# A change to a kernel

A Trainium2 kernel in raw Bass. Each change is traced through the code before it is run; then its result is given, and at the end why.

## The inputs

From the reference program:

~~~python
kernel_name = 'mk_flamingo_gated_d4_seqx_r8_a27d3c'
~~~

The reference program's inputs, by name, type and shape:

~~~text
x: float32 [32, 128, 128]
ctx_1024: float32 [32, 128, 128]
mask_BxSxS2_ff0: float32 [32, 128, 128]
mask_BxS2_ik0: int32 [32, 128]
g_xattn: float32 [4]
g_ffn: float32 [4]
L0_xattn_wq: float32 [128, 128]
L0_xattn_bq: float32 [128]
L0_xattn_wk: float32 [128, 128]
L0_xattn_bk: float32 [128]
L0_xattn_wv: float32 [128, 128]
L0_xattn_bv: float32 [128]
L0_xattn_wo: float32 [128, 128]
L0_xattn_bo: float32 [128]
L0_ffn_w1: float32 [512, 128]
L0_ffn_w2: float32 [128, 512]
L1_ffn_w_gate: float32 [512, 128]
L1_ffn_w_up: float32 [512, 128]
L1_ffn_w_down: float32 [128, 512]
L2_xattn_w_q: float32 [128, 128]
L2_xattn_w_kv: float32 [128, 16]
L2_xattn_w_concat: float32 [128, 128]
L2_ffn_switch_w: float32 [128, 8]
L2_ffn_switch_b: float32 [8]
L2_ffn_w1: float32 [8, 128, 512]
L2_ffn_b1: float32 [8, 512]
L2_ffn_w2: float32 [8, 512, 128]
L2_ffn_b2: float32 [8, 128]
L3_xattn_WQ: float32 [128, 128]
L3_xattn_WK: float32 [128, 128]
L3_xattn_WV: float32 [128, 128]
L3_xattn_WO: float32 [128, 128]
L3_ffn_W_exp: float32 [128, 512]
L3_ffn_b_exp: float32 [512]
L3_ffn_up_weights: float32 [9, 256, 2, 2]
L3_ffn_up_bias: float32 [512]
L3_ffn_down_weights: float32 [9, 256, 2, 2]
L3_ffn_W_con: float32 [512, 128]
L3_ffn_b_con: float32 [128]
L3_ffn_down_bias: float32 [128]
~~~

## The kernel

This version passes the check below. Parts that the changes do not touch are left out, as marked.

~~~python
from contextlib import ExitStack
import concourse.bass as bass
from concourse import mybir
ALU = mybir.AluOpType
ACT = mybir.ActivationFunctionType
AX = mybir.AxisListType
F32 = mybir.dt.float32
BF16 = mybir.dt.bfloat16
F16 = mybir.dt.float16
I32 = mybir.dt.int32
P = 128
NT = 32
NH, DH = 16, 8
NG, HG = 4, 4
NPART = 3
HR = 32
QT = 4
NQ = NT // QT
NP = NT // 2
HID = 512
# ... lines 21 to 23 left out
NT_PART = NT // PARTS
# ... lines 25 to 27 left out
RW = P + 1
# ... lines 29 to 36 left out
ROUTE_RING = 16
# ... lines 38 to 44 left out
SCORE_SCALE = DH ** -0.5
# ... lines 46 to 48 left out
ORDER = ["L0", "F0", "L1", "F1", "L2", "F2", "L3", "F3"]
def gated_layers(nc, A, out, q_scratch, v_scratch, o_scratch, slot_in, slot_out):
    phases = ORDER[:ORDER.index(LAST_PHASE) + 1]
    ctx = ExitStack()
    with ctx:
# ... lines 54 to 58 left out
        bank = [bank_pair[i // 2][:, i % 2, :] for i in range(8)]
        x = sb("x", [P, NT * P])
        context = sb("context", [P, NT * P])
        contextT = sb("contextT", [P, NT * P])
        k_one = sb("k_one", [P, 2, HG, QT * P])
        shared = k_one[:, :, :, :].rearrange("p b i f -> p (b i f)")
# ... lines 65 to 72 left out
        ident_bf = sb("ident_bf", [P, P], BF16)
        ident_half = sb("ident_half", [P, P], F16)
        ones = sb("ones", [P, P])
# ... lines 76 to 81 stand in the diff
        l0_T = sb("l0_T", [P, 4, P])
        bq_row = sb("bq_row", [P, P])
        bv_row = sb("bv_row", [P, P])
# ... lines 85 to 96 left out
        l2_wkv = sb("l2_wkv", [P, 2, P])
# ... lines 98 to 106 left out
        weight_ring = context[:, 0:WEIGHT_RING * (HID + BW)].rearrange("p (n f) -> p n f", f=HID + BW)
# ... lines 108 to 113 left out
        returned = (k_one[:, 0, :, :].rearrange("p i f -> p (i f)"), context[:, 0:NT_PART * P])
        keep_home = [ap.rearrange("r (t b c) -> r t b c", b=HG, c=HR)
# ... lines 116 to 124 left out
        ident_blocks = sb("ident_blocks", [P, HR])
        ident_blocks_bf = sb("ident_blocks_bf", [P, HR], BF16)
# ... lines 127 to 141 left out
        q_one = sb("q_one", [P, 2, HG, QT * P])
        mask_f = q_one[0:NT, 0, 0:2, :].rearrange("t i f -> t (i f)")
        column_no = probs_space[:, 0:HG * P].rearrange("p (b k) -> p b k", k=P)
        slot_hid = probs_space[:, 2 * HID:4 * HID].rearrange("p (b f) -> p b f", b=2)
# ... lines 146 to 151 stand in the diff
        hid2 = hid_space[:, 2 * HID:4 * HID].rearrange("p (b f) -> p b f", b=2)
        xn_ahead = q_one[:, 1, 0:2, :].rearrange("p n (j d) -> p n j d", d=P)
        xnT_ahead = q_one[:, 1, 2:4, :]
# ... lines 155 to 157 left out
        head_of = sb("head_of", [P, NH])
        one_head = sb("one_head", [P, HG])
        max_row = sb("max_row", [P, HG])
        VALS = 2 * QT
        VW = 32
        vals = sb("vals", [P, VALS, NH, VW])
        o_heads_space = sb("o_heads", [P, 4 * P])
        nmax = sb("nmax", [P, 2, 2, NH])
# ... lines 166 to 169 left out
        o_inv = sb("o_inv", [P, NH])
# ... lines 171 to 178 left out
        bit_gate = q_one[:, 1, 0:2, :].rearrange("p n f -> p (n f)").rearrange("p (n f) -> p n f", f=HID)
# ... lines 180 to 182 left out
        at = ROUTE_RING * RW
        ring = late[:, 0:at].rearrange("p (n d) -> p n d", d=RW)
        off_max = sb("off_max", [P, NT, NE])
        logits = late[:, at:at + 2 * QT * NE].rearrange("p (b t e) -> p b t e", b=2, e=NE)
        route_a = late[:, at + 64:at + 96].rearrange("p (t e) -> p t e", e=NE)
        ranks = late[:, at + 96:at + 224].rearrange("p (b n t e) -> p b n t e", b=2, n=2, e=NE)
        starts = late[:, at + 224:at + 224 + (QT + 1) * NE].rearrange("p (t e) -> p t e", e=NE)
        dest = late[:, at + 264:at + 328].rearrange("p (b t e) -> p b t e", b=2, e=NE)
        quad_m = late[:, at + 328:at + 332]
        at += 344
        slot_of, slot_w = (late[0:1, at + i * NS_PART * (NE - 1):at + (i + 1) * NS_PART * (NE - 1)]
# ... lines 194 to 202 left out
        earlier = sb("earlier", [P, P], BF16)
        slot_space = q_one[:, 1, :, :].rearrange("p i f -> p (i f)")
# ... lines 205 to 220 left out
        def shared_name(name):
            phase, _, signal = name.partition("_")
            if phase in ("a", "L1", "F3") and signal in ("xn", "xt", "xe"):
                return "tile_" + signal, {"a": 0, "L1": NQ, "F3": NQ + NT}[phase]
# ... lines 225 to 230 left out
            if name in ("a_qp", "F3_hp"):
                return "tile_proj", (phase == "F3") * 2 * NQ
# ... lines 233 to 235 left out
        def S(name):
            name = shared_name(name)[0]
            if name not in s:
                s[name] = sem(name)
            return s[name]
# ... lines 241 to 258 left out
        def tile_of(buf, t):
            return buf[:, bass.ds(t * P, P)]
        def column(buf, t):
            return buf[:, bass.ds(t, 1)]
        def over_blocks(ap, n):
            return ap.unsqueeze(1).broadcast_to([ap.shape[0], n, ap.shape[1]])
        ATT = {"L0": dict(number=0, gate=0, lag=5), "L2": dict(number=1, gate=2, lag=2),
               "L3": dict(number=2, gate=3, lag=2)}
        SPLIT_BY_POOL = ("L0", "L3")
        X_LEAD = 10
        NORMS = {"F0": 0, "L1": NT, "F1": 2 * NT, "L2": 3 * NT, "L3": 4 * NT, "F3": 5 * NT}
# ... lines 270 to 278 left out
        def first_of(quad_no):
            return quad_no % (NQ // PARTS) == 0
# ... lines 281 to 286 left out
        def iterations(layer):
            return range(-1 - PROJECT if layer == "L0" else -X_LEAD, NT + (R_ROW - QT + 1 if layer == "L2" else ATT[layer]["lag"]))
        def quad_done(t, after):
            return (t - after) // QT if (t - after) % QT == 0 and 0 <= (t - after) // QT < NQ else None
        def quad(t, lead):
            return (t + lead) // QT if (t + lead) % QT == 0 and 0 <= t + lead < NT else None
        def past(eng, name, n):
            if n > 0:
                eng.wait_ge(S(name), n)
        def xt_bank(layer, u):
            return bank[5 if layer == "F0" and u < 3 else 6]
        def rows_in(slot):
            way, n = slot % WAYS, slot // WAYS
            return (f"q_out_slot_in{way}" if way < 2 else f"st_v_slot_in{way - 2}"), 16 * (NQ // 2 + n)
        def weights_in(slot):
            way, n = slot % WAYS, slot // WAYS
            return ((f"L0_oo_slot_w{way}", 16 * (NT // 2 + n)) if way < 2 else
                    (f"L0_v_slot_w{way - 2}", 16 * (NQ // 2 + n)))
        def rows_out(slot):
            return f"G_back{slot % OUT_RING}", 16 * (slot // OUT_RING)
        def bit_pairs(layer):
# ... lines 308 to 313 stand in the diff
        def _(sp):
            tok = "b s d -> s b d"
            def layer0_weight(i, name):
                sp.dma_start(l0_nat[:, i, :], A[name]).then_inc(S("w_l0"), 16)
            def chunk_load(c):
# ... lines 319 to 326 left out
                sp.dma_start(context[:, columns].rearrange("p (b d) -> p b d", d=P),
# ... lines 328 to 331 left out
            def row(name):
                return A[name].unsqueeze(0).broadcast_to([P, A[name].shape[0]])
            def later_weights():
                sp.dma_start(l2_wq[:, :], A["L2_xattn_w_q"]).then_inc(S("w_att"), 16)
                for i in range(2):
                    sp.dma_start(l2_wkv[:, i, :].rearrange("p (h d) -> p h d", d=DH),
                                 A["L2_xattn_w_kv"][:, i * DH:(i + 1) * DH].unsqueeze(1).broadcast_to([P, NH, DH])
# ... lines 339 to 348 left out
                sp.dma_start(up_row[:, :], A["L3_ffn_up_bias"].unsqueeze(0)).then_inc(S("w_f3"), 16)
                sp.dma_start(mask_nat[:, :], A["mask_BxS2_ik0"]).then_inc(S("keep_in"), 16)
            def l0_rows():
                for t in iterations("L0"):
                    u = t - 2
                    if live(u):
                        wait(sp, "t_on", u + 1)
                        sp.dma_start(o_scratch[u].rearrange("h i d -> i h d"),
                                     o_tok[:, u % 2, :].rearrange("i (h d) -> i h d", d=DH)
# ... lines 358 to 369 left out
                    if c is not None:
                        past(sp, "t_xt", c - 1)
                        sp.wait_ge(S(f"q_out_slot_in{c % 2}"), 16 * (c // 2 + 1))
                        sp.dma_start(row_quads[c % 2].rearrange("i j (h d) -> i (j h) d", d=DH),
# ... lines 374 to 376 left out
                    if c is not None:
                        past(sp, "t_pv", 2 * (QT * c - QT))
                        sp.wait_ge(S(f"st_v_slot_in{c % 2}"), 16 * (c // 2 + 1))
                        sp.dma_start(vals[:, c % 2 * QT:c % 2 * QT + QT, :, 0:DH].rearrange("k j h d -> k (j h) d"),
# ... lines 381 to 383 left out
                    if live(c, NQ):
# ... lines 385 to 405 left out
            if "F2" in phases:
                for first, last, of in ((0, NE, slice(0, NE)), (NE, NE + 1, slice(NE - 1, NE))):
                    table = expert_w[first:last]
                    sp.dma_start(table[:, :, 0:HID], A["L2_ffn_w1"][of]).then_inc(S("w_table"), 16)
                    sp.dma_start(table[:, :, HID + NC:HID + BW],
                                 A["L2_ffn_b2"][of].unsqueeze(1).broadcast_to([last - first, P, P])
# ... lines 412 to 421 left out
            if "L2" in phases:
# ... lines 423 to 465 left out
            def store(t, p):
                u = t - 1
                if live(u):
                    wait(sp, done, u + 1 + before)
                    sp.dma_start(out[bass.ds(u, 1)].rearrange("u s d -> (u s) d"),
                                 tile_of(x, u)).then_inc(S("stored"), 16)
# ... lines 472 to 474 left out
        def _(pool):
# ... lines 476 to 517 left out
            def norm_of(first, n, keep_scale=False):
                at, mean2, diff2 = slice(first, first + n), twice_mean[:, 0:n], spread[:, 0:n]
# ... lines 520 to 540 left out
            pool.wait_ge(S("a_xn"), NQ)
# ... lines 542 to 599 left out
            def down_begins():
                for i in range(2):
                    pool.wait_ge(S(f"q_out_slot_in{i}"), 16 * NQ // 2)
# ... lines 603 to 686 left out
            if "F2" in phases:
                def norm_of_quad(c):
# ... lines 689 to 691 left out
                    for w in range(QT * c, QT * c + QT):
                        pool.tensor_scalar(ring[:, w % ROUTE_RING, 0:P], tile_of(x, w), rstd[:, w:w + 1], shift[:, w:w + 1],
                                           ALU.mult, ALU.add).then_inc(S("R_xn"), 1)
                def rows_of_quad(c):
                    pool.wait_ge(S("R_cnt"), c + 1)
                    first = starts_0[:, c // (NQ // PARTS), :] if first_of(c) else starts[:, QT, :]
# ... lines 698 to 702 left out
                    if first_of(c + 1):
                        link(pool.tensor_copy(ends[:, c // (NQ // PARTS), :], starts[:, QT, :]))
# ... lines 705 to 717 left out
                for c in range(NQ):
                    norm_of_quad(c)
                    if 1 <= c < NQ - 1:
                        rows_of_quad(c - 1)
                        scatter(c - 1)
                for s_no in range(NS):
# ... lines 724 to 729 left out
                    if s_no == 3:
                        rows_of_quad(NQ - 2)
                    elif s_no == 5:
                        scatter(NQ - 2)
                    elif s_no == 7:
                        rows_of_quad(NQ - 1)
                    elif s_no == 9:
                        scatter(NQ - 1)
                    elif s_no == 11:
                        pool.wait_ge(S("t_pv"), 2 * 2 * NT)
                        pool.iota(column_no, [[-HR, HG], [1, P]], base=0, channel_multiplier=0,
# ... lines 741 to 754 left out
        def _(act):
            def row(name):
                return A[name].unsqueeze(0).broadcast_to([P, A[name].shape[0]])
# ... lines 758 to 765 left out
            def project(c):
                n = c + 1
                if live(n, NQ):
                    act.wait_ge(S("a_norm"), chunk_of(n) + 1)
                    past(act, "a_xt", n - 1)
                    for j in range(QT):
                        u = QT * n + j
                        m = act.activation(xn_ahead[:, n % 2, j, :], tile_of(x, u), ACT.Identity,
                                           bias=shift[:, u:u + 1], scale=rstd[:, u:u + 1])
                    m.then_inc(S("a_xn"), 1)
                if live(c, NQ):
                    act.wait_ge(S("a_xt"), c + 1)
                    past(act, "a_qp", 2 * (c - 1))
                    act.activation(xnT_ahead[:, c % 2, :], bank[c % 2], ACT.Copy).then_inc(S("a_xe"), 1)
                    if c < NQ // 2:
                        act.activation(contextT[:, QT * P * c:QT * P * (c + 1)], bank[2 + c % 2], ACT.Copy
                                       ).then_inc(S("a_ctxT"), 1)
            def attention(layer):
                number, own, lag = ATT[layer]["number"], layer != "L0", ATT[layer]["lag"]
                tiles, quads = number * NT, number * NQ
                own_quads = quads - NQ
                if not own:
                    act.wait_ge(S("one_head"), 1)
                def quad_bank(c):
                    return bank[2] if layer == "L2" and c == 0 else bank[5]
                def exponentials(u, g):
                    act.wait_ge(S("t_s2"), 2 * (tiles + u) + g + 1)
                    past(act, "t_pv", 2 * (tiles + u - 1) + g + 1)
                    act.activation(probs[:, 2 * g:2 * g + 2, :, :].rearrange("k g i q -> k (g i q)"),
                                   bank_pair[1][:, :, :].rearrange("k g f -> k (g f)"),
                                   ACT.Exp).then_inc(S("t_ex"), 1)
                def one_head_keys(c, i):
                    if i == 0:
# ... lines 799 to 806 stand in the diff
                    act.wait_ge(S("t_qa"), quads + c + 1)
                    act.activation(q_one[:, c % 2, i, :], q_all[:, c % 2, :], ACT.Copy, scale=one_head[:, i:i + 1]
                                   ).then_inc(S("t_q23" if i >= 2 else "t_q01"), 1)
                def iteration(t):
                    c = quad(t, 5)
                    if c is not None:
                        past(act, "t_s1", 2 * (tiles + QT * (c - 1)))
                        act.wait_ge(S("t_qp" if own else "t_xt"), (own_quads if own else 0) + c + 1)
# ... lines 815 to 833 stand in the diff
                        one_head_keys(quad(t, 3), 2)
                    if live(t):
                        exponentials(t, 0)
                    u = t - 1
                    if live(u):
                        act.wait_ge(S("t_pv"), 2 * (tiles + u) + 2)
                        past(act, "t_ut", tiles + u - 1)
                        act.activation(o_heads[:, u % 2, :], bank[4][:, 0:2 * P], ACT.Copy).then_inc(S("t_ue"), 1)
                    u, w = t - lag, t - R_XT
                    if layer == "L2" and live(w):
                        act.wait_ge(S("R_xt"), w + 1)
                    if live(u):
                        act.wait_ge(S("t_ot"), tiles + u + 1)
                        past(act, "t_yp", tiles + u - 1)
                        act.activation(oT[:, u % 2, :], bank[7][:, 0:P], ACT.Copy).then_inc(S("t_oe"), 1)
                    if layer == "L2" and live(w):
                        past(act, "R_lp", w - 1)
                        act.activation(xnT[:, w % 2, :], bank[7][:, 2 * P:3 * P], ACT.Copy).then_inc(S("R_xe"), 1)
                    c = quad(t, 6)
                    if own and c is not None:
                        act.wait_ge(S("t_xt"), quads + c + 1)
                        past(act, "t_qp", own_quads + c)
                        act.activation(xnT_quad[:, :], quad_bank(c), ACT.Copy).then_inc(S("t_xe"), 1)
                    u = t + X_LEAD
                    if own and live(u):
                        past(act, "t_xt", quads + u // QT)
                        act.wait_ge(S("norms"), NORMS[layer] + u + 1)
                        act.activation(xn_quad[:, u % QT, :], x[:, u * P:(u + 1) * P], ACT.Identity,
                                       bias=shift[:, u:u + 1], scale=rstd[:, u:u + 1]).then_inc(S("t_xn"), 1)
                    if quad(t, 4) is not None and (own or t > -3):
                        one_head_keys(quad(t, 4), 1)
                    if quad(t, 3) is not None and (own or t > -3):
                        one_head_keys(quad(t, 3), 3)
                    if layer in SPLIT_BY_POOL and quad(t, 2) is not None:
                        one_head_queries(quad(t, 2), 0)
                    if quad(t, 2) is not None:
                        one_head_queries(quad(t, 2), 2)
                    if layer in SPLIT_BY_POOL and quad(t, 1) is not None:
                        one_head_queries(quad(t, 1), 1)
                    if quad(t, 1) is not None:
# ... lines 874 to 879 left out
            def bit_ffn(layer, gated, steps, next_iteration=None):
                pairs = bit_pairs(layer)
                for j in steps:
                    u = j + 3
                    if live(u, NP):
                        for r in range(2):
                            act.wait_ge(S("bit_hp"), 2 * (pairs + u) + r + 1)
                            if gated:
                                past(act, "bit_hm", 2 * (u - 1) + r + 1)
                                g = act.activation(bit_gate[:, r, :], bank[2 * r], ACT.Silu,
                                                   scale=small[:, u % 2, 12 + r:13 + r])
                            else:
                                past(act, "bit_ht", pairs + u - 1)
                                g = act.activation(bit_hid[:, 2 * (u % 2) + r, :], bank[2 * (u % 2) + r], ACT.Gelu,
                                                   scale=small[:, u % 2, 12 + r:13 + r])
                            g.then_inc(S("bit_ge"), 1)
                    u = j + 5
                    if live(u, NP):
                        past(act, "bit_qx", pairs + u - 1)
                        act.wait_ge(S("norms"), NORMS[layer] + 2 * u + 2)
                        for n in (2 * u, 2 * u + 1):
                            m = act.activation(xn_quad[:, n % 4, :], tile_of(x, n), ACT.Identity,
                                               bias=shift[:, n:n + 1], scale=rstd[:, n:n + 1])
                        m.then_inc(S("bit_xn"), 1)
                    u = j + 4
                    if live(u, NP):
                        act.wait_ge(S("bit_xt"), pairs + u + 1)
# ... lines 907 to 912 stand in the diff
                        past(act, "bit_yp", pairs + v - 1)
                        act.activation(bit_hidT[:, v % 2, :], bank[4 + v % 2].bitcast(F16)[:, 0:2 * HID], ACT.Copy,
                                       bias=-HALF_ZERO).then_inc(S("bit_he"), 1)
                    if next_iteration is not None and j in SCALAR_BETWEEN:
                        if j == min(SCALAR_BETWEEN):
                            act.wait_ge(S("bit_qx"), 2 * NP)
# ... lines 919 to 922 left out
            iteration = attention("L0")
            for t in iterations("L0"):
# ... lines 925 to 927 left out
                if "F0" in phases and t > NT:
                    bit_ffn("F0", False, range(t - NT - 6, t - NT - 5) if t < NT + 4 else range(-2, NP))
            if "L1" in phases:
                load_table(ACT.Exp)
                def l1(t, p):
                    if live(t + 3):
                        wait(act, "L1_xt", t + 4)
                        wait(act, "L1_sp", t + 2)
                        act.activation(xnT[:, 1 - p, :], bank[1 - p][:, 0:P], ACT.Copy).then_inc(S("L1_xe"), 1)
# ... lines 937 to 943 left out
                    if live(t):
                        wait(act, "L1_tp", t + 1)
                        wait(act, "L1_pv", t - 1)
                        act.activation(oT[:, p, :], bank[4 + p][:, 0:P], ACT.Copy).then_inc(S("L1_te"), 1)
                each_tile(act, l1, lead=3)
            if "F1" in phases:
                iteration = attention("L2")
                load_table(ACT.Silu)
                bit_ffn("F1", True, range(-5, NP), iteration)
                load_table(ACT.Exp)
            if "L2" in phases:
                for t in range(-2, NT + 2):
                    iteration(t)
            if "F2" in phases:
                last_iteration = attention("L3")
                def routing_weights(part):
                    at = slice(part * NT_PART, (part + 1) * NT_PART)
                    act.wait_ge(S("R_hot"), (part + 1) * NQ // PARTS)
                    act.activation(off_max[:, at, :], off_max[:, at, :], ACT.Exp).then_inc(S("R_exp"), 1)
                routing_weights(0)
                load_table(ACT.Gelu_apprx_tanh)
                act.wait_ge(S("t_pv"), 2 * 2 * NT)
                for t in range(-2, NS):
# ... lines 967 to 970 left out
                    if live(t + 2, NS):
                        act.wait_ge(S("G_xt"), t + 3)
                        past(act, "G_hp", t + 1)
                        act.activation(slot_xT[:, t % 2, :], bank[2 + t % 2][:, 0:P], ACT.Copy
# ... lines 975 to 982 left out
            if "L3" in phases:
                act.wait_ge(S("masks"), 1)
                act.wait_ge(S("G_yp"), NS)
                for t in range(-2, iterations("L3").stop):
# ... lines 987 to 991 left out
            if "F3" in phases:
                def f3(t, p):
                    if live(t + 2):
                        wait(act, "F3_xt", t + 3)
                        wait(act, "F3_hp", t + 1)
                        act.activation(xnT[:, p, :], bank[4 + p][:, 0:P], ACT.Copy).then_inc(S("F3_xe"), 1)
# ... lines 998 to 1008 left out
        def _(pe):
            pe.wait_ge(S("pool_set"), SET_IDENT)
            def fill_wait(n, b=7):
                for _ in range(n):
                    pe.matmul(bank[b], ones_bf[:, :], over_blocks(ones_bf[:, :], HG), start=True, stop=True)
# ... lines 1014 to 1017 left out
            def project(c):
                n = c + 1
                if live(n, NQ):
# ... lines 1021 to 1026 left out
                    for j in range(QT):
                        m = pe.transpose(bank[2 + n % 2][:, j * P:(j + 1) * P], tile_of(context, QT * n + j), ident[:, :])
                    m.then_inc(S("a_xt"), 1)
                if live(c, NQ):
# ... lines 1031 to 1038 left out
                    for j in range(QT):
                        m = pe.matmul(bank[7][:, j * P:(j + 1) * P], tile_of(contextT, QT * c + j),
                                      l0_T[:, 2, :], start=True, stop=True)
                    m.then_inc(S("a_qp"), 1)
                if c == 0:
                    for j in range(QT):
                        m = pe.matmul(bank[6][:, j * P:(j + 1) * P], tile_of(contextT, j), l0_T[:, 1, :],
                                      start=True, stop=True)
                    m.then_inc(S("t_kp"), 1)
            def attention(layer):
                number, own = ATT[layer]["number"], layer != "L0"
                lag, masked = ATT[layer]["lag"], layer == "L3"
                tiles, quads = number * NT, number * NQ
                own_tiles, own_quads = tiles - NT, quads - NQ
# ... lines 1053 to 1056 left out
                def quad_bank(c):
                    return bank[2] if layer == "L2" and c == 0 else bank[5]
                wq, wk, wv, wo = {
                    "L0": (None, l0_T[:, 1, :], None, l0_T[:, 3, :]),
                    "L2": (l2_wq[:, :], l2_wkv[:, 0, :], l2_wkv[:, 1, :], l2_wo[:, :]),
                    "L3": (l3_wq[:, :], l3_wkv[:, 0, :], l3_wkv[:, 1, :], l3_wo[:, :])}[layer]
                def group(buf, u, g):
# ... lines 1064 to 1069 stand in the diff
                        pe.wait_ge(S("t_q01"), 2 * (quads + u // QT + 1))
                        past(pe, "t_ex", 2 * (tiles + u) + g)
                    if live(v):
                        pe.wait_ge(S("t_qa"), quads + v // QT + 1)
                        pe.wait_ge(S("t_k1"), HG * (quads + v // QT + 1))
                        past(pe, "t_mx", 2 * (tiles + v) + (1 - f))
                    if masked:
                        for b in range(HG):
                            at = slice(HR * b, HR * b + HR)
                            for s in range(2):
                                if live(u):
                                    rows = slice(HR * (2 * g + s), HR * (2 * g + s) + HR)
                                    pe.matmul(bank[2 + s].rearrange("k (i q) -> k i q", i=HG)[:, :, at],
                                              future_rep[rows, b, :], over_blocks(keep_rep(rows, u, b), HG),
                                              start=b == 0, stop=False)
                                if live(v):
                                    rows = slice(HR * (2 * f + s), HR * (2 * f + s) + HR)
                                    pe.matmul(bank[s].rearrange("q (i k) -> q i k", i=HG)[:, :, at],
                                              past_rep[rows, b, :], over_blocks(ident_blocks_bf[rows, :], HG),
# ... lines 1089 to 1095 stand in the diff
                                          start=not masked, stop=True)
                            if s == 1:
                                m.then_inc(S("t_s1"), 1)
                    if live(v) and not live(u) and v < 2:
                        fill_wait(3 + 2 * (v == 1 and f == 0), 3)
                    if live(u):
                        pe.wait_ge(S("t_nm"), tiles + u + 1)
                        for s in range(2):
                            first = HR * (2 * g + s)
# ... lines 1105 to 1108 left out
                        if 2 * u + g < 2:
                            fill_wait(3)
                def weighted_values(u, g):
                    pe.wait_ge(S("t_ex"), 2 * (tiles + u) + g + 1)
# ... lines 1113 to 1119 stand in the diff
                    for s in range(2):
                        for j in range(HG):
                            first = VW * (2 * HG * g + 2 * j + s) - VW // 2 * s
                            m = pe.matmul(bank[4][32 * j:32 * j + 32, g * P:(g + 1) * P], v[:, first:first + VW],
                                          probs[:, 2 * g + j // 2, j % 2 * 2 + s, :], start=(g == 0 and s == 0), stop=(g == 1 and s == 1))
                    m.then_inc(S("t_pv"), 1)
                def done(n):
                    return tiles + max(0, min(n, NT))
                def iteration(t):
                    u, w = t - lag, t - R_XT
# ... lines 1130 to 1135 stand in the diff
                        pe.wait_ge(S("stats"), NT * 5)
                    if masked and t == -2:
                        pe.wait_ge(S("masks"), 1)
                        pe.wait_ge(S("G_ge"), NS)
                        pe.wait_ge(S("G_yo"), NS)
                    if not own and t == -2:
                        pe.wait_ge(S("a_qv"), 2 * NQ)
# ... lines 1143 to 1147 left out
                    if layer == "L2":
# ... lines 1149 to 1169 left out
                    if not own and t == CON_AT:
                        pe.wait_ge(S("w_con"), 16)
                        pe.wait_ge(S("t_kn"), quads + (t + 4) // QT + 1)
# ... lines 1173 to 1175 left out
                    if not own and t == CON_AT + 1:
                        pe.wait_ge(S("con_T"), 1)
                    c = quad(t, 6)
# ... lines 1179 to 1194 stand in the diff
                                      start=True, stop=True).then_inc(S("t_kp"), 1)
                        else:
                            pe.wait_ge(S("a_ctxT"), c + 1)
                            for j in range(QT):
                                m = pe.matmul(bank[5][:, j * P:(j + 1) * P], tile_of(contextT, QT * c + j), wk,
                                              start=True, stop=True)
                            m.then_inc(S("t_kp"), 1)
# ... lines 1202 to 1228 left out
                    if layer == "L2" and c is not None:
# ... lines 1230 to 1233 left out
                        m.then_inc(S("R_rank"), 1)
                    c = quad(t, 6)
                    if own and c is not None:
# ... lines 1237 to 1250 stand in the diff
            def quantised_weights(layer, gated):
                for i in (0, 1, 2):
                    if i == 1 and not gated:
# ... lines 1254 to 1256 left out
                    for c in range(NC):
                        m = pe.transpose(bank[i][:, :].bitcast(BF16)[:, c * P:(c + 1) * P],
                                         quant_bf[:, i, c * P:(c + 1) * P] if gated else
                                         quant_bf0[:, i // 2, c * P:(c + 1) * P], ident_bf[:, :])
                    m.then_inc(S("wqT"), 1)
                pe.wait_ge(S("wqT_out"), 2 if not gated else 5)
            def bit_ffn(layer, gated, steps, next_iteration=None):
                pairs = bit_pairs(layer)
                for j in steps:
                    u = j + 3
                    if live(u, NP):
                        pe.wait_ge(S("bit_xe"), pairs + u + 1)
                        for r in range(2):
                            xT = xqT_bf[:, u % 2, r * P:(r + 1) * P]
                            if gated:
# ... lines 1272 to 1279 left out
                    if live(v, NP):
                        pe.wait_ge(S("bit_he"), pairs + v + 1)
                        past(pe, "bit_res", 2 * (pairs + v))
                        for r in range(2):
                            for c in range(NC):
                                at = r * HID + c * P
                                m = pe.matmul(bank[7][:, r * P:(r + 1) * P], bit_hidT[:, v % 2, at:at + P],
                                              ffn_wT[:, 2, c * P:(c + 1) * P], start=(c == 0), stop=(c == NC - 1))
                        m.then_inc(S("bit_yp"), 1)
                    u = j + 4
# ... lines 1290 to 1295 stand in the diff
                        m.then_inc(S("bit_xt"), 1)
                    v = j + 2
                    if live(v, NP):
                        pe.wait_ge(S("bit_hq"), pairs + v + 1)
                        past(pe, "bit_he", pairs + v - 1)
                        for r in range(2):
                            for c in range(NC):
                                at = r * HID + c * P
                                m = pe.transpose(bank[4 + v % 2].bitcast(F16)[:, at:at + P],
# ... lines 1305 to 1307 left out
                    if next_iteration is not None and j in TENSOR_BETWEEN:
                        for t in TENSOR_BETWEEN[j]:
                            next_iteration(t)
            iteration = attention("L0")
            for t in iterations("L0"):
# ... lines 1313 to 1316 left out
                if "F0" in phases and t > NT:
                    bit_ffn("F0", False, range(t - NT - 5, t - NT - 4) if t < NT + 4 else range(-1, NP))
            if "L1" in phases:
                def l1(t, p):
# ... lines 1321 to 1324 left out
                    if live(t + 2):
                        wait(pe, "L1_xe", t + 3)
                        wait(pe, "L1_sm", t + 1)
                        pe.matmul(bank[2 + p][:, 0:P], xnT[:, p, :], tile_of(contextT, t + 2), start=True,
# ... lines 1329 to 1333 left out
                    if live(t - 1):
                        wait(pe, "L1_te", t)
                        wait(pe, "L1_res", t - 2)
                        pe.matmul(bank[7 - p][:, 0:P], oT[:, 1 - p, :], tile_of(context, t - 1), start=True,
                                  stop=True).then_inc(S("L1_pv"), 1)
                each_tile(pe, l1, lead=3)
            if "F1" in phases:
                pe.wait_ge(S("L1_res"), NT)
                quantised_weights("F1", True)
                iteration = attention("L2")
                bit_ffn("F1", True, range(-4, NP), iteration)
            if "L2" in phases:
                for t in range(-2, NT + 2):
                    iteration(t)
                    if t >= NT:
                        pe.wait_ge(S("t_mx"), 2 * 2 * NT)
# ... lines 1350 to 1356 stand in the diff
                    if t == NS_PART:
                        pe.wait_ge(S("R_slots"), 2)
                    if 0 <= t < NS:
                        expert[t] = pe.value_load(expert_int[0:1, t:t + 1], min_val=0, max_val=NE - 1)
                def last_weights():
                    pe.wait_ge(S("mask_f"), 1)
                    pe.wait_ge(S("R_cnt"), NQ)
# ... lines 1364 to 1371 left out
                for t in range(-2, NS + 1):
# ... lines 1373 to 1378 left out
                    if t == -2:
                        fill_wait(6, 0)
# ... lines 1381 to 1411 left out
            if "L3" in phases:
                for t in range(-2, iterations("L3").stop):
                    last_iteration(t)
            if "F3" in phases:
                pe.wait_ge(S("t_mx"), 2 * 3 * NT)
                pe.wait_ge(S("bf_step"), 12 * STAGES)
                fill_wait(6)
# ... lines 1419 to 1451 left out
        def _(dve):
# ... lines 1453 to 1464 left out
            def tile_stats(u):
# ... lines 1466 to 1468 left out
                dve.bn_stats(stats[:, bass.ds(u, 1), :].rearrange("p u s -> p (u s)"), tile_of(x, u)
                             ).then_inc(S("stats"), 1)
            def normed(dst, u, name):
                wait(dve, "norms", NORMS[name.partition("_")[0]] + u + 1)
                dve.tensor_scalar(dst, tile_of(x, u), column(rstd, u), column(shift, u), ALU.mult,
# ... lines 1474 to 1477 left out
            link(dve.tensor_reduce(head_of[:, :], ident[:, :].rearrange("p (h d) -> p h d", d=DH), AX.X, ALU.add))
# ... lines 1479 to 1483 left out
            dve.sem_inc(S("one_head"), 1)
# ... lines 1485 to 1495 left out
            def project(c):
# ... lines 1497 to 1509 left out
                if c == 0:
                    dve.wait_ge(S("t_kp"), 1)
                    dve.tensor_tensor(k_all[:, 0, :].rearrange("p (j d) -> p j d", d=P),
                                      bank[6].rearrange("p (j d) -> p j d", d=P), over_blocks(bk_row[:, :], QT),
                                      ALU.add).then_inc(S("t_kn"), 1)
                    chunk_stats(3)
            def attention(layer):
                number, own = ATT[layer]["number"], layer != "L0"
                lag, gate = ATT[layer]["lag"], ATT[layer]["gate"]
                tiles, quads = number * NT, number * NQ
# ... lines 1520 to 1525 left out
                def one_head_queries(c, i):
                    if i == 0:
                        past(dve, "t_s2", 2 * (tiles + QT * (c - 1)))
                        dve.wait_ge(S("t_qa"), quads + c + 1)
# ... lines 1530 to 1533 left out
                def iteration(t):
# ... lines 1535 to 1540 left out
                    if not own and c is not None and c > 0:
                        past(dve, "t_s2", 2 * (tiles + QT * (c - 1)))
                        dve.wait_ge(S("t_kp"), quads + c + 1)
                        dve.tensor_tensor(k_all[:, c % 2, :].rearrange("p (j d) -> p j d", d=P),
                                          bank[5].rearrange("p (j d) -> p j d", d=P), over_blocks(bk_row[:, :], QT),
                                          ALU.add).then_inc(S("t_kn"), 1)
# ... lines 1547 to 1576 left out
                    if live(t - 1):
# ... lines 1578 to 1580 left out
                        dve.reciprocal(o_inv[:, :], sums[:, :, DH]).then_inc(S("t_inv"), 1)
# ... lines 1582 to 1636 left out
            def mask_rows():
# ... lines 1638 to 1640 left out
                dve.tensor_copy(mask_f[:, P:(1 + HG) * P].rearrange("t (b n j) -> t b n j", b=HG, j=HR),
                                mask_f[:, 0:P].rearrange("t (b j) -> t b j", j=HR).unsqueeze(2)
                                .broadcast_to([NT, HG, HG, HR])).then_inc(S("mask_f"), 1)
# ... lines 1644 to 1667 left out
            def bit_ffn(layer, gated, steps):
                pairs = bit_pairs(layer)
                for j in steps:
                    u, v = j + 4, j + 2
                    a, b = live(u, NP), live(v, NP)
                    top, whole, inv, scale = (small[:, j % 2, i:i + 4] for i in (0, 4, 8, 12))
# ... lines 1674 to 1776 left out
            def slot_table(part, step):
                of_part = slice(part * NS_PART, (part + 1) * NS_PART)
                local = slot_no[0:1, 0:NS_PART]
                if step == 0:
                    dve.wait_ge(S("R_start"), (part + 1) * NQ // PARTS)
# ... lines 1782 to 1813 left out
            if "F2" in phases:
                def gates_of(part):
                    at = slice(part * NT_PART, (part + 1) * NT_PART)
# ... lines 1817 to 1848 left out
                def add_returned(first, last):
                    part = first // NT_PART
                    for t in range(first, last):
                        at = (t - part * NT_PART) * P
# ... lines 1853 to 1937 left out
~~~

## The check

Each version is built for the chip and then run in the instruction-level simulator with its race detector on. The run must end, and the outputs must be finite and agree with the reference within bounds. A version can fail by a data race, a semaphore race, a deadlock, NaN or inf, wrong values, a read of memory that it has not written, or a refusal by the build. The simulator fills memory that was never written with NaN and refuses most reads of bytes that still belong to an earlier tile. The race detector takes semaphore waits and drains, with what follows from them, as order. Queue order serves between TensorE's matmuls and transposes, except in the row-tile case below; on another engine it does not order a compute instruction's write after an earlier compute instruction's read, whatever the distance. It also counts as data races, when nothing orders them, two engines on one PSUM bank and 32-partition quadrant, reads included; two matmuls from different row tiles of one tiling mode into one bank and quadrant; and two Pool instructions in which different Q7 cores both read or both write the same 16 partitions, the cores being counted from each operand's start partition. A wait on an engine's compute instruction covers its earlier compute instructions. Most reads of SBUF or PSUM bytes last written under another tensor's name are refused, padding included.

## Change 1, to the kernel above

~~~diff
--- before.py
+++ after.py
@@ -76,6 +76,7 @@
         gates = sb("gates", [P, 8])
         loaded = sb("loaded", [P, 1])
         tgate = sb("tgate", [P, 8])
+        shared_keys = context
         probs_space = sb("probs_space", [P, NH * P])
         probs = probs_space[:, :].rearrange("k (g i q) -> k g i q", g=NG, i=HG)
         l0_nat = probs_space[:, 0:4 * P].rearrange("p (n d) -> p n d", d=P)
@@ -146,6 +147,7 @@
         slot_xT = xn[:, :, :]
         q_all = sb("q_all", [P, 2, QT * P])
         k_all = sb("k_all", [P, 2, QT * P])
+        shared_values = k_all[:, 1, 0:NT * DH]
         hid_space = q_one[:, 0, :, :].rearrange("p i f -> p (i f)")
         hid_bf_space = q_one[:, 1, :, :].rearrange("p i f -> p (i f)").bitcast(BF16)
         hid = hid_space[:, 0:2 * HID].rearrange("p (b f) -> p b f", b=2)
@@ -308,6 +310,7 @@
             return NP if layer == "F1" else 0
         def low_halves(ap):
             return ap.bitcast(F16).rearrange("p (f two) -> p two f", two=2)[:, 0, :]
+        KEYS_BEFORE = {"L0": 0, "L3": NQ + NP}
         SET_IDENT, SET_VALS = 5, 9
         block = ctx.enter_context(nc.Block())
         @block.sync
@@ -799,8 +802,9 @@
                         past(act, "t_s1", 2 * (tiles + QT * (c - 1)))
                         if layer == "L3" and c == 0:
                             act.wait_ge(S("B_res"), NT_PART)
-                        act.wait_ge(S("t_kn"), quads + c + 1)
-                    act.activation(k_one[:, c % 2, i, :], k_all[:, c % 2, :], ACT.Copy, scale=one_head[:, i:i + 1]
+                        act.wait_ge(S("t_kn"), NQ + 2 * c + 2 if layer == "L2" else KEYS_BEFORE[layer] + c + 1)
+                    keys = shared_keys[:, QT * P * c:QT * P * (c + 1)] if layer == "L2" else k_all[:, c % 2, :]
+                    act.activation(k_one[:, c % 2, i, :], keys, ACT.Copy, scale=one_head[:, i:i + 1]
                                    ).then_inc(S("t_k1"), 1)
                 def one_head_queries(c, i):
                     past(act, "t_s2", 2 * (tiles + QT * (c - 1)))
@@ -815,19 +819,25 @@
                         act.activation(q_all[:, c % 2, :], quad_bank(c), ACT.Copy, scale=SCORE_SCALE
                                        ).then_inc(S("t_qa"), 1)
                     c = quad(t, 4)
-                    if own and c is not None:
+                    if layer == "L3" and c is not None:
                         past(act, "t_s2", 2 * (tiles + QT * (c - 1)))
-                        act.wait_ge(S("t_kp"), quads + c + 1)
+                        act.wait_ge(S("t_kp"), NQ + c + 1)
                         act.activation(k_all[:, c % 2, :], quad_bank(c), ACT.Copy).then_inc(S("t_kn"), 1)
                     if not own and t == -6:
                         for i in range(HG):
                             one_head_keys(0, i)
                     c = quad(t, 2)
-                    if own and c is not None:
-                        act.wait_ge(S("t_vp"), own_quads + c + 1)
+                    if layer == "L3" and c is not None:
+                        act.wait_ge(S("t_vp"), c + 1)
                         past(act, "t_pv", 2 * (tiles + QT * (c - 1)))
                         act.activation(vals[:, c % 2 * QT:c % 2 * QT + QT, :, 0:DH].rearrange("k j h d -> k (j h) d"),
                                        quad_bank(c).rearrange("k (f d) -> k f d", d=DH), ACT.Copy).then_inc(S("t_ve"), 1)
+                    if layer == "L2" and c is not None:
+                        act.wait_ge(S("t_ve"), 2)
+                        past(act, "t_pv", 2 * (tiles + QT * (c - 1)))
+                        act.activation(vals[:, c % 2 * QT:c % 2 * QT + QT, :, 0:DH],
+                                       shared_values[:, QT * DH * c:QT * DH * (c + 1)].rearrange("k (j d) -> k j d", d=DH)
+                                       .unsqueeze(2).broadcast_to([P, QT, NH, DH]), ACT.Copy).then_inc(S("t_ve"), 1)
                     if quad(t, 4) is not None and (own or t > -3):
                         one_head_keys(quad(t, 4), 0)
                     if quad(t, 3) is not None and (own or t > -3):
@@ -907,6 +917,12 @@
                         past(act, "bit_hp", 2 * (pairs + u - 1))
                         act.activation(xqT_bf[:, u % 2, :], xt_bank(layer, u).bitcast(F16)[:, 0:2 * P], ACT.Copy,
                                        bias=-HALF_ZERO).then_inc(S("bit_xe"), 1)
+                        if gated:
+                            act.activation(shared_keys[:, 2 * P * u:2 * P * (u + 1)], bank[6][:, 2 * P:4 * P], ACT.Copy
+                                           ).then_inc(S("t_kn"), 1)
+                            if u % 8 == 7:
+                                act.activation(shared_values[:, u // 8 * P:(u // 8 + 1) * P], bank[6][:, P:2 * P], ACT.Copy
+                                               ).then_inc(S("t_ve"), 1)
                     v = j + 2
                     if live(v, NP):
                         act.wait_ge(S("bit_ht"), pairs + v + 1)
@@ -1064,6 +1080,8 @@
                     at = slice(u % QT * P, u % QT * P + P)
                     rows = slice(HR * g, HR * g + HR)
                     return buf[rows, u // QT % 2, at] if len(buf.shape) == 3 else buf[rows, u // QT % 2, :, at]
+                def keys_of(u, g):
+                    return tile_of(shared_keys, u)[HR * g:HR * g + HR, :] if layer == "L2" else group(k_all, u, g)
                 def pair_of_scores(u, g, v, f):
                     if live(u):
                         pe.wait_ge(S("t_q23"), 2 * (quads + u // QT + 1))
@@ -1089,7 +1107,7 @@
                                               start=b == 0, stop=False)
                     for s in range(2):
                         if live(u):
-                            pe.matmul(bank[2 + s], group(k_all, u, 2 * g + s), group(q_one, u, 2 * g + s),
+                            pe.matmul(bank[2 + s], keys_of(u, 2 * g + s), group(q_one, u, 2 * g + s),
                                       start=not masked, stop=False)
                         if live(v):
                             m = pe.matmul(bank[s], group(q_all, v, 2 * f + s), group(k_one, v, 2 * f + s),
@@ -1113,7 +1131,7 @@
                     if g == 0:
                         past(pe, "t_ue", tiles + u)
                         if own:
-                            pe.wait_ge(S("t_ve"), own_quads + u // QT + 1)
+                            pe.wait_ge(S("t_ve"), 2 + own_quads + u // QT + 1)
                         else:
                             pe.wait_ge(S(f"L0_v_slot_w{u // QT % 2}"), 16 * (u // QT // 2 + 1))
                     v = vals[:, u % VALS, :, :].rearrange("k h c -> k (h c)")
@@ -1130,6 +1148,8 @@
                     routed = layer == "L2" and live(w)
                     if layer == "L2" and t == -6:
                         pe.wait_ge(S("bit_ge"), 2 * 2 * NP)
+                        pe.wait_ge(S("t_ve"), 2)
+                        pe.wait_ge(S("t_kn"), NQ + NP)
                     if layer == "L2" and t == -3:
                         pe.wait_ge(S("bit_hm"), 2 * NP)
                     if layer == "L2" and t == 0:
@@ -1179,16 +1199,20 @@
                     if c is not None:
                         if own:
                             pe.wait_ge(S("t_xn"), own_tiles + QT * (c + 1))
-                            past(pe, "t_ve", own_quads + c)
                         else:
                             pe.wait_ge(S(f"L0_q{c % 2}"), 16 * (c // 2 + 1))
-                        past(pe, "t_kn", quads + c)
+                        if layer == "L2":
+                            past(pe, "t_qa", quads + c)
+                        else:
+                            past(pe, "t_kn", KEYS_BEFORE[layer] + c)
+                        if layer == "L3":
+                            past(pe, "t_ve", 1 + own_quads + c)
                         for j in range(QT):
                             m = pe.transpose(quad_bank(c)[:, j * P:(j + 1) * P],
                                              (xn_quad if own else row_quads[c % 2])[:, j, :], ident[:, :])
                         m.then_inc(S("t_xt"), 1)
                     c = quad(t, 5)
-                    if c is not None and (own or c > 0):
+                    if c is not None and layer != "L2" and (own or c > 0):
                         pe.wait_ge(S("t_qa"), quads + c + 1)
                         if own:
                             pe.matmul(quad_bank(c), wk, contextT[:, QT * P * c:QT * P * (c + 1)],
@@ -1237,14 +1261,14 @@
                         pe.wait_ge(S("t_xe"), own_quads + c + 1)
                         pe.matmul(quad_bank(c), wq, xnT_quad[:, :], start=True, stop=True).then_inc(S("t_qp"), 1)
                     c = quad(t, 3)
-                    if own and c is not None:
-                        pe.wait_ge(S("t_kn"), quads + c + 1)
+                    if layer == "L3" and c is not None:
+                        pe.wait_ge(S("t_kn"), KEYS_BEFORE[layer] + c + 1)
                         for j in range(QT):
                             m = pe.matmul(quad_bank(c)[:, j * P:(j + 1) * P], tile_of(contextT, QT * c + j), wv,
                                           start=True, stop=True)
                         m.then_inc(S("t_vp"), 1)
-                        if layer == "L2" and c == 0:
-                            fill_wait(8, 3)
+                    if layer == "L2" and c == 0:
+                        fill_wait(8, 3)
                     if not own:
                         project(t + PROJECT)
                 return iteration
@@ -1290,6 +1314,15 @@
                     if live(u, NP):
                         pe.wait_ge(S("bit_qx"), pairs + u + 1)
                         past(pe, "bit_xe", pairs + u)
+                        if gated:
+                            past(pe, "t_kn", NQ + u)
+                            past(pe, "t_ve", u // 8)
+                            pe.matmul(bank[6][:, 2 * P:4 * P], l2_wkv[:, 0, :], contextT[:, 2 * P * u:2 * P * (u + 1)],
+                                      start=True, stop=True)
+                            for n in (2 * u, 2 * u + 1):
+                                at = P + n % 16 * DH
+                                pe.matmul(bank[6][:, at:at + DH], tile_of(contextT, n), l2_wkv[:, 1, 0:DH],
+                                          start=True, stop=True)
                         for r in range(2):
                             m = pe.transpose(xt_bank(layer, u).bitcast(F16)[:, r * P:(r + 1) * P],
                                              low_halves(xq[:, 2 * (u % 2) + r, :]), ident_half[:, :])
@@ -1350,7 +1383,7 @@
                         fill_wait(4, 0)
             if "F2" in phases:
                 last_iteration = attention("L3")
-                pe.wait_ge(S("t_ve"), NQ)
+                pe.wait_ge(S("t_ve"), NQ + 2)
                 w2 = moe_w2[:, :, :, :].rearrange("f e c d -> f (e c d)")
                 expert = {}
                 def load_expert(t):
~~~

### Trace

1. Hunks in order.
 - `shared_keys = context` and `shared_values = k_all[:, 1, 0:NT * DH]` (256 columns) name existing buffers.
 - `KEYS_BEFORE` gives L0 0 and L3 NQ+NP = 24.
 - ACT `one_head_keys`: L2 reads `shared_keys`, with new t_kn targets.
 - ACT `iteration`: the k_all copy and the bank-to-vals copy become L3 only. L2 fills `vals` from `shared_values`.
 - ACT `bit_ffn`, gated: copies bank 6 columns 256:512 to `shared_keys` (t_kn), and columns 128:256 to `shared_values` at u = 7 and 15 (t_ve).
 - PE: `keys_of`, a t_ve offset of 2, and waits at L2 t = -6.
 - PE transposes: the bank guards change to t_qa for L2, and to t_kn plus t_ve `1 + own_quads + c` for L3.
 - PE: kp and vp matmuls become L3 only. Gated `bit_ffn` gains projections into bank 6. The F2 start waits t_ve NQ+2.

2. Bank 6 in F1. The F16 transposes fill 2P halves, which is fp32 columns 0:128. Keys fill 256:512. Values use `at = P + n % 16 * DH`: n=0 gives 128, n=15 gives 248:256, n=16 gives 128 again. The regions are disjoint. Does a start flag damage the values kept over eight steps? By the Trainium skill's PSUM page, `first_mm` clears bits and not data, and none of these outputs accumulates, so the data stays.

3. Can PE write bank 6 while ACT reads it? At u=0 the waits are trivial, and `L1_res` >= NT closed the L1 use. At u=1 PE waits bit_xe, and t_kn 9 = 8+1, which is the copy of u=0. At u=8 it waits t_kn 16 and t_ve 1, which is the value copy of u=7. At u=15 it waits t_kn 23. The final t_ve 2 and t_kn 24 are waited at L2 t=-6. These exclusions hold.

4. Can that t=-6 wait hang? The same place already waits `bit_ge` 64, which needs ACT's u=15 Silu at j=12. ACT's last key and value copies stand at j=11. They come earlier on ACT and need only bit_xt from PE's j=11. No cycle appears.

5. Key contents and counts. u writes columns 256u:256u+256; quad c needs u=2c and 2c+1, so t_kn = 8+2c+2. c=0 gives 10 and c=7 gives 24, which match. PE reads after t_kn 24. `l2_wkv[:, 1, 0:DH]` holds one head of a broadcast over heads, so repeating it over NH gives the former values. The arrival wait for l2_wkv (w_att) before F1 is not visible, so nothing is concluded there.

6. Lifetimes. `context` is last read under L1 by PE, closed by `L1_res`. The later weight ring in context is filled by lines left out, though Pool's printed F2 code places its slot loop after the norms of all quads. `shared_values` is read by ACT until L2 c=7. The L3 write of k_all slot 1 waits t_kp, which PE issues after L2 weighted values that waited t_ve 10. That orders the write after the reads.

7. L2 bank guard. The last reader of a quad's bank is now the q_all copy. `past(pe, "t_qa", quads + c)` at c=1 waits 9, the first L2 copy; at c=7 it waits 15. Bank 2, used for c=0, is read before t_qa 9, and scores need t_q23, which needs t_qa. The bank is safe in L2.

8. t_ve totals. F1 gives 2, L2 brings it to 10, L3 gives 11 to 18. The consumer wait `2 + own_quads + u // QT + 1` gives 3 for L2 c=0, 11 for L3 c=0 and 18 for L3 c=7. Those are right. The F2 wait of NQ+2 = 10 is right.

9. L3 bank guard. `past(pe, "t_ve", 1 + own_quads + c)` has own_quads = 8. For c=1 it waits 10. The copy of L3 quad 0 out of `quad_bank(0)` is increment 11. Value 10 was reached by L2's last copy, and PE had already waited for it at F2's start. For c=2 it waits 11 where quad 1's copy is 12; for c=7 it waits 16 where quad 6's copy is 17. The guard is one short for every c >= 1.

10. Does another wait order that read? Take c=1, PE at t=-2.
 - PE issued vp of quad 0 into bank 5 at t=-3.
 - ACT reads bank 5 for `vals` at its own t=-2, after `t_vp` >= 1.
 - PE's transposes of quad 1 write the same bank 5, since `quad_bank` is bank 5 in L3.
 - `t_xn` >= own_tiles+8 is met by u=7, issued at ACT t=-3, before the values copy.
 - `past t_kn` 24+1 is the keys copy of quad 0 at ACT t=-4, again earlier.
 - At t=-2 PE also waits masks, G_ge NS and G_yo NS, which belong to masks and F2. G_ge is finished before ACT enters L3's t=-2.

11. Could score work at t=-2 help? Tile 0 is not yet live for exponentials, so no t_ex covers the copy. `t_k1` for quad 0 comes from ACT t=-4 and -3, before the copy too, and t_qa for quad 0 is at t=-5. No printed wait carries ACT's t=-2 values copy to PE. Lines 1143 to 1147 are hidden, but they stand outside the hunk that sets this guard.

12. Consequence. PE may write bank 5 over all four quadrants while ACT reads it. The PSUM page says such a pair on one bank and quadrant is a collision, and the hardware does not arbitrate. The detector counts it as a race. Overwritten values could also follow, but the unordered pair is met first.

13. Weighing: F1's projections and the L2 counts close. The L3 guard is short by one at seven quads, with no substitute in the printed lines. The forecast is a data race on PSUM bank 5, between ACT's L3 values copy of quad 0 and PE's transposes of quad 1.

Verdict before the run: it fails with a data race (chance of passing: 5 in 100).

### Result

The version failed with a data race.

~~~text
PsumBankConflict: PSUM bank conflict (core 0): PE WRITE(bank45) and the earlier Activation READ(bank45) both use PSUM bank 5, partitions 0-31, and nothing orders them: the earlier instruction is Activation instruction #1073 and engine PE is only synchronized with Activation instructions through #1072.
Prior Instruction I-6084 : ACT Activation wait:S[t_pv]>=120 out=[dt.float32@vals_set:[[4096, 128], [32, 64], [1, 8]]] in=[dt.float32@bank45_set+512:[[1024, 128], [1, 512]], 0, 1, 0] func=ActivationFunctionType.Copy  update:S[t_ve]++1
Current Instruction I-15050 :  PE Matmult wait:S[t_ve]>=10 out=[dt.float32@bank45_set+512:[[1024, 128], [1, 128]]] in=[dt.float32@ident_set:[[128, 128], [1, 128]], dt.float32@xn_quad_set:[[512, 128], [1, 128]]] start_tensor_calc=True stop_tensor_calc=True is_transpose=True tile_size=(128, 128) tile_position=(0, 0) 
~~~

## Trying a fix

Step 9 found it. ACT #1073 (I-6084) is L3's copy of quad 0, its `t_pv` 120 being 2 * (64 - 4), and makes `t_ve` 11. PE's I-15050, transposing quad 1, waits only for 10. The guard must count to `2 + own_quads + c`.

~~~diff
--- before.py
+++ after.py
@@ -1207,5 +1207,5 @@
                             past(pe, "t_kn", KEYS_BEFORE[layer] + c)
                         if layer == "L3":
-                            past(pe, "t_ve", 1 + own_quads + c)
+                            past(pe, "t_ve", 2 + own_quads + c)
                         for j in range(QT):
                             m = pe.transpose(quad_bank(c)[:, j * P:(j + 1) * P],
~~~

For L3 quad c the wait becomes 10 + c, exactly the copy of quad c-1, from 11 at c=1 to 17 at c=7. That copy needs only `t_vp` from PE's preceding iteration and older `t_pv`, so no cycle appears. Quad 0 waits for 10, already reached. The remaining risk is a second fault hidden behind this one, in the left-out users of `context`, `k_all` or `t_ve`; the printed counts close, which favours a pass. Chance of passing: 80 in 100.

The patched version passed the check.

The pass confirms that counting to quad 0's own copy orders that read before PE's write; the patched version was not run on a chip. The patch cures the fault with the least count that covers it, and gives up no overlap the change meant to have and no part of it. The same line serves quads 2 to 7. The printed counts show no other target to mend. The `t_vp` and `t_pv` named before the run are only the copy's own waits: it also stands behind ACT's earlier instructions, some of whose producers are in left-out lines. That no cycle closes there rests on the pass. F1's projections and L2's copies passed only together with this line.

## Why change 1 failed

The deciding rule is on the Trainium skill's PSUM page: two engines may not use one bank and 32-partition quadrant unordered, reads included. Before the change L2 left `t_ve` at 8, so `own_quads + c` at c=1 named the first L3 copy itself.

On a chip (not run) the skill page describes a hardware error and wrong read data for such a collision. PE could also replace quad 0's projected values before ACT reads them, so a chip is exposed too.

The trace in hindsight. Step 9 decided it, and step 10 ruled out `t_xn` and `t_kn` as substitutes for c=1. Recounted, these hold: 2, 10, 11 to 18 for `t_ve`, and 10 and 24 for the L2 key waits.

Two side remarks are false, and the verdict rests on neither. Step 1 says that the kp matmuls become L3 only. Their condition is `layer != "L2" and (own or c > 0)`, so L0 keeps them for c > 0; only the vp matmuls are L3 only. Step 4 says that ACT's last copies need only `bit_xt`. They also stand behind `past(act, "bit_hp", 2 * (pairs + u - 1))`, which is 60 at u=15 and is met by PE's u=13 matmuls at j=10. They stand as well behind ACT's own Silu of u=14 at j=11, which waits for PE's u=14 matmuls at j=11. PE issues those before its j=11 transposes, so the conclusion stays.

Steps 9 and 13 count seven quads. The substitutes were tested only for c=1, and the message confirms only that pair. The result settles step 11's doubt about lines 1143 to 1147: no wait there covers #1073. The patched version's pass supports steps 3 to 8 in the simulator only, the weight arrival left open in step 5 and the context reuse in step 6 included. No second fault showed.

To carry over. When a change adds early increments to a counting semaphore, recompute every later target on it, both the consumer's wait and the buffer-reuse wait. Name the exact increment each target must cover.
